# A change to a kernel

A Trainium2 kernel in Tile. Each change is traced through the code before it is run; then its result is given, and at the end why.

## The inputs

From the reference program:

~~~python
kernel_name = 'mk_adj_preln_d2_adj_512_32636e'
def setup_inputs(seed: int = 0):
    np.random.seed(seed)
    _w = jnp.asarray
    def _rec_inputs():
        import jax
        import jax.numpy as jnp
        _gk = jax.random.key(seed)
        x = 7.22e-05 + 1 * jax.random.normal(jax.random.fold_in(_gk, 1), (64, 256, 512), jnp.float32)
        _w = (1.0 + jnp.arange(256, dtype=jnp.float32)) ** -0.5
        _w = _w / _w.mean()
        _pij = jnp.clip(0.015625 * _w[:, None] * _w[None, :], 0.0, 1.0)
        _a = jax.random.uniform(jax.random.fold_in(_gk, 2), (256, 256)) < _pij
        _a = jnp.logical_or(_a, jnp.eye(256, dtype=bool))
        adj = _a.astype(jnp.int32)
        return x, adj
    x, adj = _rec_inputs()
    def _L0_gnn_setup():
        import jax, jax.numpy as jnp
        import numpy as np
        B, N, D = (8, 2048, 512)
        NEG_SLOPE = 0.2
        key = jax.random.key(seed)
        k1, k2, k3, k4, k5 = jax.random.split(key, 5)
        x = jax.random.normal(k1, (B, N, D), dtype=jnp.float32)
        adj = jax.random.randint(k2, (N, N), 0, 2, dtype=jnp.int32)
        adj = jnp.maximum(adj, jnp.eye(N, dtype=jnp.int32))
        W = jax.random.normal(k3, (D, D), dtype=jnp.float32) * (1.0 / np.sqrt(D))
        a_src = jax.random.normal(k4, (D,), dtype=jnp.float32) * (1.0 / np.sqrt(D))
        a_dst = jax.random.normal(k5, (D,), dtype=jnp.float32) * (1.0 / np.sqrt(D))
        return {'x': x, 'adj': adj, 'W': W, 'a_src': a_src, 'a_dst': a_dst}
    _L0_gnn_all = _L0_gnn_setup()
    _L0_gnn_in = {k: v for k, v in _L0_gnn_all.items() if k in ('W', 'a_src', 'a_dst', )}
    del _L0_gnn_all
    def _L1_gnn_setup():
        import jax, jax.numpy as jnp
        import numpy as np
        D_MODEL = 512
        NUM_HEADS = 8
        D_HEAD = D_MODEL // NUM_HEADS
        B, N = (4, 2048)
        key = jax.random.key(seed)
        ks = jax.random.split(key, 10)
        s = 1.0 / np.sqrt(D_MODEL)
        inp = {'h': jax.random.normal(ks[0], (B, N, D_MODEL), dtype=jnp.float32), 'adj': jax.random.randint(ks[1], (N, N), 0, 2, dtype=jnp.int32), 'Wq': jax.random.uniform(ks[2], (D_MODEL, D_MODEL), jnp.float32, -s, s), 'bq': jax.random.uniform(ks[3], (D_MODEL,), jnp.float32, -s, s), 'Wk': jax.random.uniform(ks[4], (D_MODEL, D_MODEL), jnp.float32, -s, s), 'bk': jax.random.uniform(ks[5], (D_MODEL,), jnp.float32, -s, s), 'Wv': jax.random.uniform(ks[6], (D_MODEL, D_MODEL), jnp.float32, -s, s), 'bv': jax.random.uniform(ks[7], (D_MODEL,), jnp.float32, -s, s), 'Wo': jax.random.uniform(ks[8], (D_MODEL, D_MODEL), jnp.float32, -s, s), 'bo': jax.random.uniform(ks[9], (D_MODEL,), jnp.float32, -s, s)}
        return inp
    _L1_gnn_all = _L1_gnn_setup()
    _L1_gnn_in = {k: v for k, v in _L1_gnn_all.items() if k in ('Wq', 'bq', 'Wk', 'bk', 'Wv', 'bv', 'Wo', 'bo', )}
    del _L1_gnn_all
    return {
        "x": x,
        "adj": adj,
        "L0_gnn_W": _L0_gnn_in["W"],
        "L0_gnn_a_src": _L0_gnn_in["a_src"],
        "L0_gnn_a_dst": _L0_gnn_in["a_dst"],
        "L1_gnn_Wq": _L1_gnn_in["Wq"],
        "L1_gnn_bq": _L1_gnn_in["bq"],
        "L1_gnn_Wk": _L1_gnn_in["Wk"],
        "L1_gnn_bk": _L1_gnn_in["bk"],
        "L1_gnn_Wv": _L1_gnn_in["Wv"],
        "L1_gnn_bv": _L1_gnn_in["bv"],
        "L1_gnn_Wo": _L1_gnn_in["Wo"],
        "L1_gnn_bo": _L1_gnn_in["bo"],
    }
~~~

## The kernel

This version passes the check below. Parts that the changes do not touch are left out, as marked.

~~~python
from contextlib import ExitStack
from functools import partial
import concourse.bass as bass
import concourse.tile as tile
from concourse import mybir
from concourse.masks import make_identity
from concourse._compat import with_exitstack
F32 = mybir.dt.float32
I32 = mybir.dt.int32
AF = mybir.ActivationFunctionType
ALU = mybir.AluOpType
AX = mybir.AxisListType
PSUM = bass.MemoryType.PSUM
P = 128
HEADS = 8
NEG_SLOPE = 0.2
EPS = 1e-5
MASKED = -3.0e38
FLOOR = -1.0e30
GB = 1
Q = 32
END = object()
# ... lines 23 to 40 left out
):
    nc = tc.nc
    B, N, D = x.shape
    NC = N // P
    DC = D // P
    NT = GB * NC
    TOK = NT * P
    G = B // GB
    DH = D // HEADS
    HD = D // 2
    SCALE = 1.0 / DH**0.5
    assert D == 512 and N == 256 and B % GB == 0 and DH == 64
    const = ctx.enter_context(tc.tile_pool(name="const", bufs=1))
    dram = ctx.enter_context(tc.tile_pool(name="dram", bufs=1, space=bass.MemoryType.DRAM))
    x_rows = x.rearrange("b n d -> (b n) d")
    out_rows = out.rearrange("b n d -> (b n) d")
    def load_row(t, src):
        nc.gpsimd.dma_start(t, bass.AP(tensor=src.tensor, offset=src.offset, ap=[[0, P], [1, D]]))
    def load_col(t, src):
        nc.gpsimd.dma_start(t, src.rearrange("(c p) -> p c", p=P))
    ident = const.tile([P, P], F32, tag="ident", name="ident")
    make_identity(nc, ident)
    ones = const.tile([P, P], F32, tag="ones", name="ones")
    nc.gpsimd.memset(ones, 1.0)
    half = const.tile([P, 2, Q], F32, tag="half", name="half")
# ... lines 66 to 68 left out
    minus_half = const.tile([P, NT], F32, tag="minus_half", name="minus_half")
    nc.gpsimd.memset(minus_half, -0.5)
    bo_b = const.tile([P, D], F32, tag="bo_b", name="bo_b")
    cols = {
        nm: const.tile([P, DC], F32, tag=f"{nm}_c", name=f"{nm}_c") for nm in ("bv", "bq", "bk")
    }
    def token_stats(mv, x_t, nm, small):
        st = small.tile([P, 6], F32, tag="st", name=f"st{nm}")
        nc.vector.bn_stats(st, x_t)
        nc.vector.bn_aggr(mv, st)
    def inverse_std(mv, nm, small):
        ve = small.tile([P, NT], F32, tag="ve", name=f"ve{nm}")
        nc.vector.tensor_scalar_add(ve, mv[:, :, 1], EPS)
        rstd = small.tile([P, NT], F32, tag="rstd", name=f"rstd{nm}")
        nc.gpsimd.tensor_tensor(rstd, ve, minus_half, op=ALU.pow)
        return rstd
    def norm_stats(xt, nm, small):
        mv = small.tile([P, NT, 2], F32, tag="mv", name=f"mv{nm}")
        for t in range(NT):
            token_stats(mv[:, t, :], xt[:, t, :], f"{nm}_{t}", small)
        return mv, inverse_std(mv, nm, small)
    def project_rows(dst, hT, w_t, t):
        for c in range(DC):
            nc.tensor.matmul(
                dst, hT[:, c, t * P : (t + 1) * P], w_t[:, c, :], start=(c == 0), stop=(c == DC - 1)
            )
    def project_T(dst, hT, w_t, e):
        for c in range(DC):
            nc.tensor.matmul(
                dst, w_t[:, c, e * P : (e + 1) * P], hT[:, c, :], start=(c == 0), stop=(c == DC - 1)
            )
    flag = const.tile([1, 1], I32, tag="flag", name="flag")
    def bounded():
        weights = ctx_b.enter_context(tc.tile_pool(name="weights", bufs=1))
        big = ctx_b.enter_context(tc.tile_pool(name="big", bufs=1))
        work = ctx_b.enter_context(tc.tile_pool(name="work", bufs=1))
        small = ctx_b.enter_context(tc.tile_pool(name="small", bufs=3))
        ps_mm = ctx_b.enter_context(tc.tile_pool(name="ps_mm", bufs=8, space=PSUM))
        def bank(shape, name):
            return ps_mm.tile(shape, F32, tag="mm", name=name)
        B11, B21, B22, T1, T2, T3, T4N = range(7)
        def load_w(src, name):
            t = weights.tile([P, DC, D], F32, tag=name, name=name)
            nc.sync.dma_start(t, src.rearrange("(c p) e -> p c e", p=P))
            return t
        def load_quarters(src, name):
            wt = weights.tile([P, 7, DC // 2, HD], F32, tag=name, name=name)
            for slot, i, j in ((B11, 0, 0), (B21, 1, 0), (B22, 1, 1), (T3, 0, 1)):
                nc.sync.dma_start(wt[:, slot, :, :], quarter_of(src, i, j))
            return wt
        def quarter_of(src, i, j):
            return src[i * HD : (i + 1) * HD, j * HD : (j + 1) * HD].rearrange(
                "(c p) e -> p c e", p=P
            )
        def combine_w(wt):
            nc.vector.tensor_sub(wt[:, T1], wt[:, T3], wt[:, B11])
            nc.vector.tensor_sub(wt[:, T2], wt[:, B22], wt[:, T1])
            nc.vector.tensor_sub(wt[:, T3], wt[:, B22], wt[:, T3])
            nc.vector.tensor_sub(wt[:, T4N], wt[:, B21], wt[:, T2])
        def combine(a, name):
            s = work.tile([P, 4, DC // 2, P], F32, tag=name[0], name="_".join(name))
            nc.vector.tensor_add(s[:, 0], a(1, 0), a(1, 1))
            nc.vector.tensor_sub(s[:, 1], s[:, 0], a(0, 0))
            nc.vector.tensor_sub(s[:, 2], a(0, 0), a(1, 0))
            nc.vector.tensor_sub(s[:, 3], a(0, 1), s[:, 1])
            return s
        def products(a, s, name, product, read):
            plan = (
                (a(0, 0), B11),
                (s[:, 1], T2),
                (a(0, 1), B21),
                (s[:, 2], T3),
                (s[:, 0], T1),
                (a(1, 1), T4N),
                (s[:, 3], B22),
            )
            for n, (left, slot) in enumerate(plan):
                ps = bank([P, D], f"{name}_{n}")
                product(ps, left, slot)
                read(n, ps)
                yield
        def add_up(n, ps, dst, s2):
            if n == 1:
                nc.vector.tensor_add(s2, dst(0, 0), ps)
# ... lines 153 to 161 left out
            elif n == 6:
                nc.vector.tensor_add(dst(0, 1), dst(0, 1), ps)
        def product_rows(wt, dst, left, slot):
            for c in range(2):
                nc.tensor.matmul(
                    dst[:, 0:HD], left[:, c, :], wt[:, slot, c, :], start=c == 0, stop=c == 1
                )
        def product_cols(wts, dst, left, slot):
            for n, wt in enumerate(wts):
                for e in range(2):
                    at = (2 * n + e) * P
                    for c in range(2):
                        nc.tensor.matmul(
                            dst[:, at : at + P], wt[:, slot, c, e * P : (e + 1) * P], left[:, c, :],
                            start=c == 0, stop=c == 1,
                        )
        xts = {}
        def load_group(g):
            xt = big.tile([P, NT, D], F32, tag="x", name=f"x_{g}", bufs=6)
            nc.sync.dma_start(
                xt, x_rows[g * TOK : (g + 1) * TOK, :].rearrange("(t p) d -> p t d", p=P)
            )
            xts[g] = xt
        load_group(0)
        w_sb = load_w(w, "w_sb")
        a_rows = [work.tile([P, D], F32, tag=f"aT{j}", name=f"a_row_{j}", bufs=2 - j) for j in range(2)]
        load_row(a_rows[0], a_src)
        load_row(a_rows[1], a_dst)
        adj_sb = work.tile([P, NC, N], I32, tag="e1", name="adj_sb", bufs=2)
        nc.gpsimd.dma_start(adj_sb, adj.rearrange("(c p) m -> p c m", p=P))
        load_group(1)
        wq_sb = load_quarters(wqT, "wq_sb")
        wk_sb = load_quarters(wkT, "wk_sb")
        load_group(2)
        wo_sb = load_w(woT, "wo_sb")
        wv_sb = load_quarters(wvT, "wv_sb")
        for nm, src in (("bv", bv), ("bq", bq), ("bk", bk)):
            load_col(cols[nm], src)
        load_row(bo_b, bo)
        wa = [weights.tile([P, D], F32, tag=f"wa_{j}", name=f"wa_{j}") for j in range(2)]
        maskT = weights.tile([P, NC, N], F32, tag="maskT", name="maskT")
        def node_weights():
            wa_c = weights.tile([P, 2, DC], F32, tag="wa_c", name="wa_c")
            for c in range(DC):
                for j in range(2):
                    junk = work.tile([P, D], F32, tag="junk", name=f"junk_a_{j}_{c}")
                    nc.vector.scalar_tensor_tensor(
                        junk, w_sb[:, c, :], 1.0, a_rows[j], op0=ALU.mult, op1=ALU.mult,
                        accum_out=wa_c[:, j, c : c + 1],
                    )
            for j in range(2):
                pa = bank([P, D], f"pwa_{j}")
                for c in range(DC):
                    nc.tensor.transpose(
                        pa[:, c * P : (c + 1) * P], wa_c[:, j, c : c + 1].to_broadcast([P, P]), ident
                    )
                (nc.vector.tensor_copy if j else nc.scalar.copy)(wa[j], pa)
        def edge_mask():
            adj_f = work.tile([P, NC, N], F32, tag="em", name="adj_f", bufs=2)
            nc.vector.tensor_scalar(adj_f, adj_sb, 0.0, None, op0=ALU.not_equal)
            pm = bank([P, NC, N], "pmask")
            for m in range(NC):
                for c in range(NC):
                    nc.tensor.transpose(
                        pm[:, m, c * P : (c + 1) * P], adj_f[:, c, m * P : (m + 1) * P], ident
                    )
            nc.scalar.copy(maskT, pm)
        bias0 = weights.tile([P, 4], F32, tag="bias0", name="bias0")
        bias10 = weights.tile([P, 4], F32, tag="bias10", name="bias10")
        def prepare_qk():
            for n, col in enumerate((cols["bq"], cols["bk"])):
                nc.vector.tensor_copy(bias0[:, 2 * n : 2 * n + 2], col[:, 0:2])
                nc.vector.tensor_sub(bias10[:, 2 * n : 2 * n + 2], col[:, 2:4], col[:, 0:2])
            combine_w(wq_sb)
            combine_w(wk_sb)
        def output_bias():
            pb = bank([P, D], "pbias")
            for c in range(DC):
                nc.tensor.matmul(
                    pb,
                    cols["bv"][:, c : c + 1].to_broadcast([P, P]),
                    wo_sb[:, c, :],
                    start=(c == 0),
                    stop=(c == DC - 1),
                )
            nc.vector.tensor_add(bo_b, pb, bo_b)
        def constants():
            def whole(wt, src, nm):
                b12 = work.tile([P, DC // 2, HD], F32, tag="b12", name=f"b12_{nm}", bufs=2)
                nc.gpsimd.dma_start(b12, quarter_of(src, 0, 1))
                return ((wt[:, B11], b12), (wt[:, B21], wt[:, B22]))
            ok = weights.tile([P, 2 * DC + 5], F32, tag="ok", name="ok")
            diag = weights.tile([P, P], F32, tag="diag", name="diag")
# ... lines 255 to 257 left out
            rows = weights.tile([P, 2 * DC], F32, tag="rows", name="rows")
            for n in range(2):
                w_q = whole((wq_sb, wk_sb)[n], (wqT, wkT)[n], "qk"[n])
                pgs = [bank([P, P], f"pgram_{n}_{e}") for e in range(DC)]
                for e in range(DC):
# ... lines 263 to 266 left out
                gms = [
                    work.tile([P, P], F32, tag="gram", name=f"gram_{n}_{e}", bufs=DC) for e in range(DC)
# ... lines 269 to 276 left out
                gms = [
                    work.tile([P, P], F32, tag="gram", name=f"gram2_{n}_{e}", bufs=DC)
# ... lines 279 to 287 left out
                for e in range(DC):
                    j = n * DC + e
                    ab = work.tile([P, P], F32, tag="gabs", name=f"gabs_{j}")
# ... lines 291 to 293 left out
            junk = work.tile([P, D], F32, tag="junk", name="junk_b")
            sq = weights.tile([P, 4], F32, tag="sq", name="sq")
# ... lines 296 to 300 left out
            for j, src in enumerate((bq, bk)):
                row = work.tile([1, D], F32, tag="b12", name=f"brow_{j}", bufs=2)
# ... lines 303 to 310 left out
            big_v = weights.tile([P, 1], F32, tag="big_v", name="big_v")
            wv_q = whole(wv_sb, wvT, "v")
            svs = weights.tile([P, 2 * DC], F32, tag="svs", name="svs")
            for c in range(DC):
                for j in range(2):
                    sqv = work.tile([P, HD], F32, tag="junk", name=f"sqv_{c}_{j}")
# ... lines 317 to 321 left out
                yield
            nc.vector.tensor_reduce(big_v, svs, AX.X, ALU.add)
            nc.vector.tensor_scalar(
                ok[:, 2 * DC + 4 : 2 * DC + 5], big_v, 1.0e8, None, op0=ALU.is_le
            )
            okm = weights.tile([P, 1], F32, tag="okm", name="okm")
            nc.vector.tensor_reduce(okm, ok, AX.X, ALU.min)
            yield
            pk = bank([1, 1], "pok")
            nc.tensor.matmul(pk, okm, ones[:, 0:1], start=True, stop=True)
            nc.vector.tensor_scalar(flag, pk, P - 0.5, None, op0=ALU.is_lt)
        nodes, edges, sums0, lefts, norms, qkv, vs, outs = {}, {}, {}, {}, {}, {}, {}, {}
        def normalize0(g):
            xt = xts[g]
            mv, rstd = norm_stats(xt, f"0_{g}", small)
            nmr = small.tile([P, NT], F32, tag="nmr", name=f"nmr_{g}")
            yield
            nc.vector.scalar_tensor_tensor(
                nmr, mv[:, :, 0], -1.0, rstd, op0=ALU.mult, op1=ALU.mult
            )
            h = big.tile([P, NT, D], F32, tag="h", name=f"h_{g}", bufs=2)
            es = small.tile([P, NT], F32, tag="es", name=f"es_{g}")
            ed = small.tile([P, NT], F32, tag="ed", name=f"ed_{g}")
            for t in range(NT):
                nc.scalar.activation(
                    h[:, t, :], xt[:, t, :], AF.Relu, bias=nmr[:, t : t + 1], scale=rstd[:, t : t + 1]
                )
            yield
            for t in range(NT):
                for dst, a in ((es, 0), (ed, 1)):
                    junk = work.tile([P, D], F32, tag="junk", name=f"junk_{g}_{t}")
                    nc.vector.scalar_tensor_tensor(
                        junk, h[:, t, :], 1.0, wa[a], op0=ALU.mult, op1=ALU.mult,
                        accum_out=dst[:, t : t + 1],
                    )
            edl = small.tile([P, NT], F32, tag="edl", name=f"edl_{g}")
            nc.vector.tensor_scalar_mul(edl, ed, NEG_SLOPE)
            nodes[g] = h, es, ed, edl
            yield
        def weights0(g):
# ... lines 362 to 367 left out
            e1 = work.tile([P, NC, N], F32, tag="e1", name=f"e1_{g}", bufs=2)
            e2 = work.tile([P, NC, N], F32, tag="e2", name=f"e2_{g}")
            for m in range(NC):
                nc.scalar.activation(e1[:, m, :], pe, AF.Exp, bias=ed[:, m : m + 1])
                nc.scalar.activation(
                    e2[:, m, :], pe, AF.Exp, bias=edl[:, m : m + 1], scale=NEG_SLOPE
                )
            yield
            nc.vector.tensor_max(e1, e1, e2)
            em = work.tile([P, NC, N], F32, tag="em", name=f"em_{g}", bufs=2)
            nc.vector.tensor_mul(em, e1, maskT)
            esum = work.tile([P, N], F32, tag="esum", name=f"esum_{g}")
            nc.vector.tensor_add(esum, em[:, 0, :], em[:, 1, :])
            edges[g] = em, esum
            yield
        def aggregate0(g):
            h = nodes.pop(g)[0]
            em, esum = edges.pop(g)
            uT = big.tile([P, DC, TOK], F32, tag="uT", name=f"uT_{g}")
            for dp in range(0, DC, 2):
                pu = bank([P, 2, N], f"pu_{g}_{dp}")
                for d in range(2):
                    for m in range(NC):
                        nc.tensor.matmul(
                            pu[:, d, :],
                            h[:, m, (dp + d) * P : (dp + d + 1) * P],
                            em[:, m, :],
                            start=(m == 0),
                            stop=(m == NC - 1),
                        )
                nc.scalar.copy(uT[:, dp : dp + 2, :], pu)
                yield
            rs = small.tile([P, NT], F32, tag="rs", name=f"rs_{g}")
            ps = bank([P, NT], f"ps_{g}")
            for t in range(NT):
                nc.tensor.matmul(
                    ps[:, t : t + 1], esum[:, t * P : (t + 1) * P], ones[:, 0:1], start=True, stop=True
                )
            yield
            nc.vector.tensor_scalar_max(rs, ps, 1e-38)
            nc.vector.reciprocal(rs, rs)
            sums0[g] = uT, rs
            yield
        def project_half(dst, left, w_t, t, n):
            for c in (2 * n, 2 * n + 1):
                nc.tensor.matmul(
                    dst, left(c, t), w_t[:, c, :], start=(c == 0), stop=(c == DC - 1)
                )
        def transform0(g):
            xt = xts[g]
            uT, rs = sums0.pop(g)
            def left(c, t):
                return uT[:, c, t * P : (t + 1) * P]
            for t in range(NT):
                po = bank([P, D], f"po0_{g}_{t}")
                project_half(po, left, w_sb, t, 0)
                yield
                project_half(po, left, w_sb, t, 1)
                nc.vector.scalar_tensor_tensor(
                    xt[:, t, :], po, rs[:, t : t + 1], xt[:, t, :], op0=ALU.mult, op1=ALU.add
                )
                yield
        def normalize1(g):
            xt = xts[g]
            mv = small.tile([P, NT, 2], F32, tag="mv", name=f"mv1_{g}")
            for t in range(NT):
                token_stats(mv[:, t, :], xt[:, t, :], f"1_{g}_{t}", small)
                if t == 0:
                    yield
            rstd = inverse_std(mv, f"1_{g}", small)
            yield
            nmr = small.tile([P, NT], F32, tag="nmr1", name=f"nmr1_{g}")
            nc.vector.scalar_tensor_tensor(
                nmr, mv[:, :, 0], -1.0, rstd, op0=ALU.mult, op1=ALU.mult
            )
            norms[g] = big.tile([P, NT, D], F32, tag="xn", name=f"xn_{g}")
            for t in range(NT):
                nc.scalar.activation(
                    norms[g][:, t, :], xt[:, t, :], AF.Identity,
                    bias=nmr[:, t : t + 1], scale=rstd[:, t : t + 1],
                )
            yield
        def transpose1(g):
            xn = norms.pop(g)
            hT = big.tile([P, DC, TOK], F32, tag="hT", name=f"hT_{g}")
            def a(t, j):
                return hT[:, 2 * j : 2 * j + 2, t * P : (t + 1) * P]
# ... lines 455 to 464 left out
        def project_qk(g):
            a, s = lefts[g]
            halves = [
                big.tile([P, 4, TOK], F32, tag=f"qk{j}", name=f"qk{j}_{g}")
                for j in range(2)
            ]
            s2 = work.tile([P, 4, P], F32, tag="s2", name=f"s2_{g}")
            def dst(i, j):
                return halves[j][:, :, i * P : (i + 1) * P]
            def read(n, ps):
                ps = ps.rearrange("p (c n) -> p c n", c=4)
                if n == 0:
                    for c in range(4):
                        nc.scalar.activation(
                            dst(0, 0)[:, c, :], ps[:, c, :], AF.Identity, bias=bias0[:, c : c + 1]
                        )
                elif n == 4:
                    p5 = work.tile([P, 4, P], F32, tag="p5", name=f"p5_{g}")
                    for c in range(4):
                        nc.scalar.activation(
                            p5[:, c, :], ps[:, c, :], AF.Identity, bias=bias10[:, c : c + 1]
                        )
                    ps = p5
                add_up(n, ps, dst, s2)
            qkv[g] = halves
            yield from products(a, s, f"pqk_{g}", partial(product_cols, (wq_sb, wk_sb)), read)
        def project_v(g):
            a, s = lefts.pop(g)
            v = [big.tile([P, NT, HD], F32, tag=f"v{j}", name=f"v{j}_{g}") for j in range(2)]
            s2 = work.tile([P, HD], F32, tag="s2v", name=f"s2v_{g}")
            vs[g] = v
            def dst(i, j):
                return v[j][:, i, :]
            def read(n, ps):
                if n == 0:
                    nc.scalar.copy(dst(0, 0), ps[:, 0:HD])
                add_up(n, ps[:, 0:HD], dst, s2)
            yield from products(a, s, f"pv_{g}", partial(product_rows, wv_sb), read)
        def attention(g):
# ... lines 504 to 506 left out
            def scores(e):
                ex = work.tile([P, 2, NC, N], F32, tag="ex", name=f"ex_{g}_{e}", bufs=2)
# ... lines 509 to 523 left out
            def masks(e, ex):
                for r in range(2):
                    nc.vector.tensor_mul(ex[:, r, :, :], ex[:, r, :, :], maskT)
                sm = work.tile([P, 2, N], F32, tag="sm", name=f"sm_{g}_{e}", bufs=4)
                nc.vector.tensor_add(sm, ex[:, :, 0, :], ex[:, :, 1, :])
                return sm
            def values(j, pair):
# ... lines 531 to 543 left out
                aT.append(work.tile([P, 2, N], F32, tag=f"aT{j}", name=f"aT{j}_{g}", bufs=2 - j))
# ... lines 545 to 564 left out
            rc = work.tile([P, N], F32, tag="rc", name=f"rc_{g}")
            nc.vector.reciprocal(rc, psm)
            rb = work.tile([P, DC, N], F32, tag="rb", name=f"rb_{g}")
            for e in range(DC):
                for r in range(2):
# ... lines 570 to 575 left out
                    )
            outs[g] = aT, rb
            yield
        def scale(g):
            aT, rb = outs.pop(g)
            for j in range(2):
                nc.vector.tensor_mul(aT[j], aT[j], rb[:, 2 * j : 2 * j + 2, :])
            outs[g] = aT
            yield
        def output(g):
            xt = xts.pop(g)
            aT = outs.pop(g)
            def left(c, t):
                return aT[c // 2][:, c % 2, t * P : (t + 1) * P]
            for t in range(NT):
                po = bank([P, D], f"po1_{g}_{t}")
                project_half(po, left, wo_sb, t, 0)
                yield
                project_half(po, left, wo_sb, t, 1)
                nc.vector.tensor_add(xt[:, t, :], po, xt[:, t, :])
                row = (g * NT + t) * P
                nc.sync.dma_start(out_rows[row : row + P, :], xt[:, t, :])
                yield
        def load(g):
            load_group(g)
            yield
        running = {}
        def step(stage, g):
            if 0 <= g < G:
                if (stage, g) not in running:
                    running[stage, g] = stage(g)
                next(running[stage, g])
        def steps(*todo):
            for stage, g in todo:
                step(stage, g)
        side = constants()
        def aside(n=1):
            for _ in range(n):
                next(side, END)
        K, V, W, O = (project_qk, 0), (project_v, 0), (transform0, 1), (output, -2)
        N0, E0, U0, N1, X1 = (
            (normalize0, 2), (weights0, 2), (aggregate0, 2), (normalize1, 1), (transpose1, 1)
        )
        A, A_OLD = (attention, 0), (attention, -1)
        second = [
            W, N1, E0, K, W, W, N1, A_OLD, A, N1, E0, A, V, A, V, V, V, V, U0, V, V,
            X1, U0, X1, U0, X1, U0, A, A, (scale, -1),
        ]
        period = [(load, 3), A_OLD, K, A_OLD, O, K, O, N0, K, O, N0, K, O, N0, K, W, K] + second
        last = [A_OLD, A_OLD, A_OLD, O, O, O, O, (scale, -1)]
        steps((normalize0, 0), (normalize0, 0))
        node_weights()
        edge_mask()
        steps((normalize0, 0), (weights0, 0))
        aside()
        steps((normalize0, 1), (weights0, 0), (aggregate0, 0), (aggregate0, 0))
        prepare_qk()
        steps((aggregate0, 0), (aggregate0, 0), (normalize0, 1), (transform0, 0), (transform0, 0))
        steps((normalize1, 0), (transform0, 0), (transform0, 0), (normalize1, 0))
        aside(2)
        step(normalize1, 0)
        aside()
        output_bias()
        steps((transpose1, 0), (transpose1, 0), (transpose1, 0))
        first = [
            (load, 3), K, (normalize0, 1), K, (weights0, 1), K, N0, K, (weights0, 1), N0, K,
            (aggregate0, 1), (aggregate0, 1), N0, K, (aggregate0, 1), (aggregate0, 1), W,
        ]
        for i in range(G + 2):
            for n, (stage, ahead) in enumerate(last if i == G else period if i else first + second):
                g = i + ahead
                if i == 0 and ahead == 1 and stage in (normalize0, weights0, aggregate0):
                    g = 1
                if i == 0 and n == len(first):
                    combine_w(wv_sb)
                step(stage, g)
                if i and n % 2:
                    aside()
        assert next(side, END) is END
        for gen in running.values():
            assert next(gen, END) is END
    def general():
        big = ctx_g.enter_context(tc.tile_pool(name="gbig", bufs=1))
        work = ctx_g.enter_context(tc.tile_pool(name="gwork", bufs=2))
        small = ctx_g.enter_context(tc.tile_pool(name="gsmall", bufs=2))
        ps_mm = ctx_g.enter_context(tc.tile_pool(name="gps_mm", bufs=2, space=PSUM))
        ps_tr = ctx_g.enter_context(tc.tile_pool(name="gps_tr", bufs=2, space=PSUM))
        ps_sc = ctx_g.enter_context(tc.tile_pool(name="gps_sc", bufs=2, space=PSUM))
        whole = {}
        for nm, src in (("w", w), ("wq", wqT), ("wk", wkT), ("wv", wvT), ("wo", woT)):
            whole[nm] = big.tile([P, DC, D], F32, tag=f"g{nm}", name=f"g{nm}")
            nc.sync.dma_start(whole[nm], src.rearrange("(c p) e -> p c e", p=P))
        adj_sb = big.tile([P, NC, N], I32, tag="gadj", name="gadj")
        nc.gpsimd.dma_start(adj_sb, adj.rearrange("(c p) m -> p c m", p=P))
        bqs_c = big.tile([P, DC], F32, tag="gbqs", name="gbqs")
        nc.vector.tensor_scalar_mul(bqs_c, cols["bq"], SCALE)
        a_src_b = big.tile([P, D], F32, tag="a_src_b", name="a_src_b")
        a_dst_b = big.tile([P, D], F32, tag="a_dst_b", name="a_dst_b")
        for t, src in ((a_src_b, a_src), (a_dst_b, a_dst)):
# ... lines 675 to 677 left out
        mbias = big.tile([P, NC, N], F32, tag="mbias", name="mbias")
        nc.vector.tensor_scalar(mbias, adj_sb, 0.0, MASKED, op0=ALU.is_equal, op1=ALU.mult)
        def normed_T(xt, nm):
            mv, rstd = norm_stats(xt, nm, small)
            hT = big.tile([P, DC, TOK], F32, tag="ghT", name=f"ghT{nm}")
            for t in range(NT):
                xn = work.tile([P, D], F32, tag="gxn", name=f"gxn{nm}_{t}")
# ... lines 685 to 688 left out
                pt = ps_tr.tile([P, DC, P], F32, tag="gtr", name=f"gpt{nm}_{t}")
# ... lines 690 to 693 left out
        def numerators(z, nm, floor):
            nmx = small.tile([P, 1], F32, tag="gnmx", name=f"gnmx{nm}")
            nc.vector.tensor_reduce(nmx, z, AX.X, ALU.max)
            nc.vector.tensor_scalar(nmx, nmx, FLOOR, -1.0, op0=ALU.max, op1=ALU.mult)
            pr = work.tile([P, N], F32, tag="gpr", name=f"gpr{nm}")
            sm = small.tile([P, 1], F32, tag="gsm", name=f"gsm{nm}")
# ... lines 700 to 702 left out
            rc = small.tile([P, 1], F32, tag="grc", name=f"grc{nm}")
            nc.vector.reciprocal(rc, sm)
            pp = ps_tr.tile([P, NC, P], F32, tag="gtr", name=f"gpp{nm}")
            for m in range(NC):
                nc.tensor.transpose(pp[:, m, :], pr[:, m * P : (m + 1) * P], ident)
            pT = work.tile([P, NC, P], F32, tag="gpT", name=f"gpT{nm}")
            nc.vector.tensor_copy(pT, pp)
            return pT, rc
        with tc.For_i(0, G * TOK, TOK) as at:
            xt = big.tile([P, NT, D], F32, tag="gx", name="gx")
# ... lines 713 to 716 left out
            wh = big.tile([P, NT, D], F32, tag="gwh", name="gwh")
            es = small.tile([P, NT], F32, tag="ges", name="ges")
            ed = small.tile([P, NT], F32, tag="ged", name="ged")
            for t in range(NT):
                pw = ps_mm.tile([P, D], F32, tag="gmm", name=f"gpw_{t}")
                project_rows(pw, hT, whole["w"], t)
                nc.scalar.copy(wh[:, t, :], pw)
                for dst, a in ((ed, a_dst_b), (es, a_src_b)):
                    junk = work.tile([P, D], F32, tag="gjunk", name=f"gjunk_{t}")
# ... lines 726 to 729 left out
            for b in range(GB):
                per = ps_tr.tile([P, N], F32, tag="gtr", name=f"gper_{b}")
# ... lines 732 to 736 left out
                for c in range(NC):
                    t = b * NC + c
                    z = work.tile([P, N], F32, tag="gz", name=f"gz_{t}")
# ... lines 740 to 744 left out
                    po = ps_mm.tile([P, D], F32, tag="gmm", name=f"gpo0_{t}")
# ... lines 746 to 753 left out
            qT = big.tile([P, DC, TOK], F32, tag="gqT", name="gqT")
            kT = big.tile([P, DC, TOK], F32, tag="gkT", name="gkT")
            v = big.tile([P, NT, D], F32, tag="gv", name="gv")
            for e in range(DC):
                pq = ps_mm.tile([P, TOK], F32, tag="gmm", name=f"gpq_{e}")
# ... lines 759 to 762 left out
                pk = ps_mm.tile([P, TOK], F32, tag="gmm", name=f"gpk_{e}")
                project_T(pk, hT, whole["wk"], e)
                nc.vector.tensor_scalar_add(kT[:, e, :], pk, cols["bk"][:, e : e + 1])
            for t in range(NT):
                pv = ps_mm.tile([P, D], F32, tag="gmm", name=f"gpv_{t}")
                project_rows(pv, hT, whole["wv"], t)
                nc.scalar.copy(v[:, t, :], pv)
            for t in range(NT):
                b, c = divmod(t, NC)
                nc.vector.tensor_add(xt[:, t, :], xt[:, t, :], bo_b)
                av = work.tile([P, D], F32, tag="gav", name=f"gav_{t}")
                for h in range(HEADS):
                    e, r = divmod(h, 2)
                    rows = slice(r * DH, (r + 1) * DH)
                    psc = ps_sc.tile([P, N], F32, tag="gsc", name=f"gpsc_{t}_{h}")
# ... lines 778 to 784 left out
                    z = work.tile([P, N], F32, tag="gz", name=f"gz1_{t}_{h}")
                    nc.vector.tensor_add(z, psc, mbias[:, c, :])
                    pT, rc = numerators(z, f"1_{t}_{h}", None)
                    pav = ps_sc.tile([P, DH], F32, tag="gav", name=f"gpav_{t}_{h}")
# ... lines 789 to 797 left out
                pa = ps_tr.tile([P, DC, P], F32, tag="gtr", name=f"gpa_{t}")
                for c in range(DC):
                    nc.tensor.transpose(pa[:, c, :], av[:, c * P : (c + 1) * P], ident)
                aT = work.tile([P, DC, P], F32, tag="gaT", name=f"gaT_{t}")
                nc.scalar.copy(aT, pa)
                po = ps_mm.tile([P, D], F32, tag="gmm", name=f"gpo1_{t}")
                project_rows(po, aT, whole["wo"], 0)
                nc.vector.tensor_add(xt[:, t, :], po, xt[:, t, :])
            nc.sync.dma_start(
                out_rows[bass.ds(at, TOK), :].rearrange("(t p) d -> p t d", p=P), xt
            )
    with ExitStack() as ctx_b:
        engines = {
            mybir.EngineType.PE, mybir.EngineType.DVE, mybir.EngineType.Activation,
            mybir.EngineType.SP,
        }
        with tc.manual_schedule(engines=engines):
            bounded()
    flag_dram = dram.tile([1, 1], I32, tag="flag_dram", name="flag_dram")
    nc.sync.dma_start(flag_dram, flag)
    unproven = nc.values_load(flag_dram[0:1, 0:1], min_val=0, max_val=1)
    with tc.If(unproven > 0):
        with ExitStack() as ctx_g:
            general()
_INS = [
# ... lines 823 to 825 left out
_TRANSPOSED = {"L1_gnn_Wq", "L1_gnn_Wk", "L1_gnn_Wv", "L1_gnn_Wo"}
def kernel(**inputs):
# ... lines 828 to 834 left out
    for name in _INS:
# ... lines 836 to 838 left out
        args.append(nc.dram_tensor(f"in_{name}_dram", a.shape, _mybir.dt.from_np(a.dtype), kind="ExternalInput").ap())
    shape = _np.asarray(inputs["x"]).shape
    args.append(nc.dram_tensor("out_0_dram", shape, _mybir.dt.float32, kind="ExternalOutput").ap())
# ... lines 842 to 846 left out
~~~

## The check

Each version is built for the chip and then run in the instruction-level simulator with its race detector on. The run must end, and the outputs must be finite and agree with the reference within bounds. A version can fail by a data race, a semaphore race, a deadlock, NaN or inf, wrong values, a read of memory that it has not written, or a refusal by the build. The simulator fills memory that was never written with NaN and refuses most reads of bytes that still belong to an earlier tile. Tile gives a tile its slot at its first write; tiles of one tag take their slots in the order in which the code first writes them, while other ready work may be reordered; a deadlock over slots is found when the kernel is built.

## Change 1, to the kernel above

~~~diff
--- before.py
+++ after.py
@@ -76,9 +76,9 @@
         st = small.tile([P, 6], F32, tag="st", name=f"st{nm}")
         nc.vector.bn_stats(st, x_t)
         nc.vector.bn_aggr(mv, st)
-    def inverse_std(mv, nm, small):
+    def inverse_std(var, nm, small, scale=1.0):
         ve = small.tile([P, NT], F32, tag="ve", name=f"ve{nm}")
-        nc.vector.tensor_scalar_add(ve, mv[:, :, 1], EPS)
+        nc.vector.tensor_scalar(ve, var, scale, EPS, op0=ALU.mult, op1=ALU.add)
         rstd = small.tile([P, NT], F32, tag="rstd", name=f"rstd{nm}")
         nc.gpsimd.tensor_tensor(rstd, ve, minus_half, op=ALU.pow)
         return rstd
@@ -86,7 +86,7 @@
         mv = small.tile([P, NT, 2], F32, tag="mv", name=f"mv{nm}")
         for t in range(NT):
             token_stats(mv[:, t, :], xt[:, t, :], f"{nm}_{t}", small)
-        return mv, inverse_std(mv, nm, small)
+        return mv, inverse_std(mv[:, :, 1], nm, small)
     def project_rows(dst, hT, w_t, t):
         for c in range(DC):
             nc.tensor.matmul(
@@ -107,10 +107,6 @@
         def bank(shape, name):
             return ps_mm.tile(shape, F32, tag="mm", name=name)
         B11, B21, B22, T1, T2, T3, T4N = range(7)
-        def load_w(src, name):
-            t = weights.tile([P, DC, D], F32, tag=name, name=name)
-            nc.sync.dma_start(t, src.rearrange("(c p) e -> p c e", p=P))
-            return t
         def load_quarters(src, name):
             wt = weights.tile([P, 7, DC // 2, HD], F32, tag=name, name=name)
             for slot, i, j in ((B11, 0, 0), (B21, 1, 0), (B22, 1, 1), (T3, 0, 1)):
@@ -127,10 +123,10 @@
             nc.vector.tensor_sub(wt[:, T4N], wt[:, B21], wt[:, T2])
         def combine(a, name):
             s = work.tile([P, 4, DC // 2, P], F32, tag=name[0], name="_".join(name))
-            nc.vector.tensor_add(s[:, 0], a(1, 0), a(1, 1))
-            nc.vector.tensor_sub(s[:, 1], s[:, 0], a(0, 0))
-            nc.vector.tensor_sub(s[:, 2], a(0, 0), a(1, 0))
-            nc.vector.tensor_sub(s[:, 3], a(0, 1), s[:, 1])
+            nc.gpsimd.tensor_tensor(s[:, 0], a(1, 0), a(1, 1), op=ALU.add)
+            nc.gpsimd.tensor_tensor(s[:, 1], s[:, 0], a(0, 0), op=ALU.subtract)
+            nc.gpsimd.tensor_tensor(s[:, 2], a(0, 0), a(1, 0), op=ALU.subtract)
+            nc.gpsimd.tensor_tensor(s[:, 3], a(0, 1), s[:, 1], op=ALU.subtract)
             return s
         def products(a, s, name, product, read):
             plan = (
@@ -183,17 +179,20 @@
             )
             xts[g] = xt
         load_group(0)
-        w_sb = load_w(w, "w_sb")
+        w_c = [big.tile([P, 2, D], F32, tag=tag, name=f"w_{tag}") for tag in ("hT", "xn")]
+        for i in range(2):
+            nc.sync.dma_start(w_c[i], w[i * HD : (i + 1) * HD, :].rearrange("(c p) e -> p c e", p=P))
         a_rows = [work.tile([P, D], F32, tag=f"aT{j}", name=f"a_row_{j}", bufs=2 - j) for j in range(2)]
         load_row(a_rows[0], a_src)
         load_row(a_rows[1], a_dst)
         adj_sb = work.tile([P, NC, N], I32, tag="e1", name="adj_sb", bufs=2)
         nc.gpsimd.dma_start(adj_sb, adj.rearrange("(c p) m -> p c m", p=P))
         load_group(1)
+        w_sb = load_quarters(w, "w_sb")
         wq_sb = load_quarters(wqT, "wq_sb")
         wk_sb = load_quarters(wkT, "wk_sb")
         load_group(2)
-        wo_sb = load_w(woT, "wo_sb")
+        wo_sb = load_quarters(woT, "wo_sb")
         wv_sb = load_quarters(wvT, "wv_sb")
         for nm, src in (("bv", bv), ("bq", bq), ("bk", bk)):
             load_col(cols[nm], src)
@@ -206,7 +205,7 @@
                 for j in range(2):
                     junk = work.tile([P, D], F32, tag="junk", name=f"junk_a_{j}_{c}")
                     nc.vector.scalar_tensor_tensor(
-                        junk, w_sb[:, c, :], 1.0, a_rows[j], op0=ALU.mult, op1=ALU.mult,
+                        junk, w_c[c // 2][:, c % 2, :], 1.0, a_rows[j], op0=ALU.mult, op1=ALU.mult,
                         accum_out=wa_c[:, j, c : c + 1],
                     )
             for j in range(2):
@@ -234,22 +233,24 @@
                 nc.vector.tensor_sub(bias10[:, 2 * n : 2 * n + 2], col[:, 2:4], col[:, 0:2])
             combine_w(wq_sb)
             combine_w(wk_sb)
+        def whole(wt, src, nm):
+            b12 = work.tile([P, DC // 2, HD], F32, tag="b12", name=f"b12_{nm}", bufs=2)
+            nc.gpsimd.dma_start(b12, quarter_of(src, 0, 1))
+            return ((wt[:, B11], b12), (wt[:, B21], wt[:, B22]))
         def output_bias():
+            wo_q = whole(wo_sb, woT, "o")
             pb = bank([P, D], "pbias")
-            for c in range(DC):
-                nc.tensor.matmul(
-                    pb,
-                    cols["bv"][:, c : c + 1].to_broadcast([P, P]),
-                    wo_sb[:, c, :],
-                    start=(c == 0),
-                    stop=(c == DC - 1),
-                )
+            for j in range(2):
+                for c in range(DC):
+                    nc.tensor.matmul(
+                        pb[:, j * HD : (j + 1) * HD],
+                        cols["bv"][:, c : c + 1].to_broadcast([P, P]),
+                        wo_q[c // 2][j][:, c % 2, :],
+                        start=(c == 0),
+                        stop=(c == DC - 1),
+                    )
             nc.vector.tensor_add(bo_b, pb, bo_b)
         def constants():
-            def whole(wt, src, nm):
-                b12 = work.tile([P, DC // 2, HD], F32, tag="b12", name=f"b12_{nm}", bufs=2)
-                nc.gpsimd.dma_start(b12, quarter_of(src, 0, 1))
-                return ((wt[:, B11], b12), (wt[:, B21], wt[:, B22]))
             ok = weights.tile([P, 2 * DC + 5], F32, tag="ok", name="ok")
             diag = weights.tile([P, P], F32, tag="diag", name="diag")
             nc.vector.memset(diag, 0.0)
@@ -326,22 +327,34 @@
             )
             okm = weights.tile([P, 1], F32, tag="okm", name="okm")
             nc.vector.tensor_reduce(okm, ok, AX.X, ALU.min)
-            yield
+            for _ in range(12):
+                yield
             pk = bank([1, 1], "pok")
             nc.tensor.matmul(pk, okm, ones[:, 0:1], start=True, stop=True)
             nc.vector.tensor_scalar(flag, pk, P - 0.5, None, op0=ALU.is_lt)
         nodes, edges, sums0, lefts, norms, qkv, vs, outs = {}, {}, {}, {}, {}, {}, {}, {}
         def normalize0(g):
             xt = xts[g]
-            mv, rstd = norm_stats(xt, f"0_{g}", small)
-            nmr = small.tile([P, NT], F32, tag="nmr", name=f"nmr_{g}")
-            yield
-            nc.vector.scalar_tensor_tensor(
-                nmr, mv[:, :, 0], -1.0, rstd, op0=ALU.mult, op1=ALU.mult
-            )
             h = big.tile([P, NT, D], F32, tag="h", name=f"h_{g}", bufs=2)
             es = small.tile([P, NT], F32, tag="es", name=f"es_{g}")
             ed = small.tile([P, NT], F32, tag="ed", name=f"ed_{g}")
+            nmean = small.tile([P, NT], F32, tag="nmean", name=f"nmean_{g}")
+            ssq = small.tile([P, NT], F32, tag="ssq", name=f"ssq_{g}")
+            for t in range(NT):
+                nc.scalar.activation(
+                    h[:, t, :], xt[:, t, :], AF.Copy, accum_out=nmean[:, t : t + 1]
+                )
+            nc.vector.tensor_scalar_mul(nmean, nmean, -1.0 / D)
+            yield
+            for t in range(NT):
+                nc.scalar.activation(
+                    h[:, t, :], xt[:, t, :], AF.Square, bias=nmean[:, t : t + 1],
+                    accum_out=ssq[:, t : t + 1],
+                )
+            rstd = inverse_std(ssq, f"0_{g}", small, 1.0 / D)
+            yield
+            nmr = small.tile([P, NT], F32, tag="nmr", name=f"nmr_{g}")
+            nc.vector.tensor_mul(nmr, nmean, rstd)
             for t in range(NT):
                 nc.scalar.activation(
                     h[:, t, :], xt[:, t, :], AF.Relu, bias=nmr[:, t : t + 1], scale=rstd[:, t : t + 1]
@@ -375,9 +388,9 @@
             yield
             nc.vector.tensor_max(e1, e1, e2)
             em = work.tile([P, NC, N], F32, tag="em", name=f"em_{g}", bufs=2)
-            nc.vector.tensor_mul(em, e1, maskT)
+            nc.gpsimd.tensor_tensor(em, e1, maskT, op=ALU.mult)
             esum = work.tile([P, N], F32, tag="esum", name=f"esum_{g}")
-            nc.vector.tensor_add(esum, em[:, 0, :], em[:, 1, :])
+            nc.gpsimd.tensor_tensor(esum, em[:, 0, :], em[:, 1, :], op=ALU.add)
             edges[g] = em, esum
             yield
         def aggregate0(g):
@@ -406,27 +419,29 @@
             yield
             nc.vector.tensor_scalar_max(rs, ps, 1e-38)
             nc.vector.reciprocal(rs, rs)
-            sums0[g] = uT, rs
-            yield
-        def project_half(dst, left, w_t, t, n):
-            for c in (2 * n, 2 * n + 1):
-                nc.tensor.matmul(
-                    dst, left(c, t), w_t[:, c, :], start=(c == 0), stop=(c == DC - 1)
-                )
+            def a(t, j):
+                return uT[:, 2 * j : 2 * j + 2, t * P : (t + 1) * P]
+            sums0[g] = a, combine(a, ("us", str(g))), rs
+            yield
+        def spread(ps, shape):
+            return ps[:, 0:HD].unsqueeze(1).to_broadcast(shape)
         def transform0(g):
-            xt = xts[g]
-            uT, rs = sums0.pop(g)
-            def left(c, t):
-                return uT[:, c, t * P : (t + 1) * P]
-            for t in range(NT):
-                po = bank([P, D], f"po0_{g}_{t}")
-                project_half(po, left, w_sb, t, 0)
-                yield
-                project_half(po, left, w_sb, t, 1)
+            a, s, rs = sums0.pop(g)
+            xt = xts[g].rearrange("p t (j d) -> p t j d", j=2)
+            def add(i, j, ps):
+                dst = xt[:, i, :, :] if j is None else xt[:, i, j, :]
+                src = spread(ps, [P, 2, HD]) if j is None else ps[:, 0:HD]
                 nc.vector.scalar_tensor_tensor(
-                    xt[:, t, :], po, rs[:, t : t + 1], xt[:, t, :], op0=ALU.mult, op1=ALU.add
-                )
-                yield
+                    dst, src, rs[:, i : i + 1], dst, op0=ALU.mult, op1=ALU.add
+                )
+            where = (
+                ((0, None), (1, None)), ((1, None), (0, 1)), ((0, 0),), ((1, None),), ((1, 1), (0, 1)),
+                ((1, 0),), ((0, 1),),
+            )
+            def read(n, ps):
+                for i, j in where[n]:
+                    add(i, j, ps)
+            yield from products(a, s, f"po0_{g}", partial(product_rows, w_sb), read)
         def normalize1(g):
             xt = xts[g]
             mv = small.tile([P, NT, 2], F32, tag="mv", name=f"mv1_{g}")
@@ -434,7 +449,7 @@
                 token_stats(mv[:, t, :], xt[:, t, :], f"1_{g}_{t}", small)
                 if t == 0:
                     yield
-            rstd = inverse_std(mv, f"1_{g}", small)
+            rstd = inverse_std(mv[:, :, 1], f"1_{g}", small)
             yield
             nmr = small.tile([P, NT], F32, tag="nmr1", name=f"nmr1_{g}")
             nc.vector.scalar_tensor_tensor(
@@ -580,22 +595,27 @@
             aT, rb = outs.pop(g)
             for j in range(2):
                 nc.vector.tensor_mul(aT[j], aT[j], rb[:, 2 * j : 2 * j + 2, :])
-            outs[g] = aT
+            def a(t, j):
+                return aT[j][:, :, t * P : (t + 1) * P]
+            outs[g] = a, combine(a, ("as", str(g)))
             yield
         def output(g):
             xt = xts.pop(g)
-            aT = outs.pop(g)
-            def left(c, t):
-                return aT[c // 2][:, c % 2, t * P : (t + 1) * P]
-            for t in range(NT):
-                po = bank([P, D], f"po1_{g}_{t}")
-                project_half(po, left, wo_sb, t, 0)
-                yield
-                project_half(po, left, wo_sb, t, 1)
-                nc.vector.tensor_add(xt[:, t, :], po, xt[:, t, :])
+            a, s = outs.pop(g)
+            quarters = xt.rearrange("p t (j d) -> p (t j) d", j=2)
+            where = (
+                quarters, quarters[:, 1:4, :], quarters[:, 0:1, :], quarters[:, 2:4, :],
+                quarters[:, 1:4:2, :], quarters[:, 2:3, :], quarters[:, 1:2, :],
+            )
+            def store(t):
                 row = (g * NT + t) * P
                 nc.sync.dma_start(out_rows[row : row + P, :], xt[:, t, :])
-                yield
+            def read(n, ps):
+                dst = where[n]
+                nc.vector.tensor_add(dst, spread(ps, [P, dst.shape[1], HD]), dst)
+                if n >= 5:
+                    store(6 - n)
+            yield from products(a, s, f"po1_{g}", partial(product_rows, wo_sb), read)
         def load(g):
             load_group(g)
             yield
@@ -618,28 +638,33 @@
         )
         A, A_OLD = (attention, 0), (attention, -1)
         second = [
-            W, N1, E0, K, W, W, N1, A_OLD, A, N1, E0, A, V, A, V, V, V, V, U0, V, V,
-            X1, U0, X1, U0, X1, U0, A, A, (scale, -1),
+            E0, K, O, A_OLD, A, E0, W, W, W, V, W, W, V, W, W, N1, N1, V, N1, A, V, A,
+            U0, V, V, U0, V, X1, X1, X1, U0, U0, A, A, (scale, -1),
         ]
-        period = [(load, 3), A_OLD, K, A_OLD, O, K, O, N0, K, O, N0, K, O, N0, K, W, K] + second
-        last = [A_OLD, A_OLD, A_OLD, O, O, O, O, (scale, -1)]
-        steps((normalize0, 0), (normalize0, 0))
+        period = [
+            (load, 3), A_OLD, K, A_OLD, O, K, N0, O, K, N0, O, K, N0, O, K, O, N0, K, O,
+        ] + second
+        last = [A_OLD, A_OLD, A_OLD, O, O, O, O, O, O, O, (scale, -1)]
+        steps((normalize0, 0), (normalize0, 0), (normalize0, 0))
         node_weights()
         edge_mask()
         steps((normalize0, 0), (weights0, 0))
         aside()
-        steps((normalize0, 1), (weights0, 0), (aggregate0, 0), (aggregate0, 0))
+        steps((normalize0, 1), (weights0, 0), (normalize0, 1), (aggregate0, 0), (aggregate0, 0))
+        combine_w(w_sb)
+        steps((aggregate0, 0), (aggregate0, 0), (normalize0, 1))
+        steps((transform0, 0), (transform0, 0), (transform0, 0))
         prepare_qk()
-        steps((aggregate0, 0), (aggregate0, 0), (normalize0, 1), (transform0, 0), (transform0, 0))
-        steps((normalize1, 0), (transform0, 0), (transform0, 0), (normalize1, 0))
+        steps((transform0, 0), (transform0, 0), (transform0, 0), (transform0, 0))
+        steps((normalize1, 0), (normalize1, 0))
         aside(2)
         step(normalize1, 0)
         aside()
         output_bias()
         steps((transpose1, 0), (transpose1, 0), (transpose1, 0))
         first = [
-            (load, 3), K, (normalize0, 1), K, (weights0, 1), K, N0, K, (weights0, 1), N0, K,
-            (aggregate0, 1), (aggregate0, 1), N0, K, (aggregate0, 1), (aggregate0, 1), W,
+            (load, 3), K, (normalize0, 1), K, (weights0, 1), K, N0, K, (weights0, 1), N0, K, N0,
+            (aggregate0, 1), (aggregate0, 1), N0, K, (aggregate0, 1), (aggregate0, 1),
         ]
         for i in range(G + 2):
             for n, (stage, ahead) in enumerate(last if i == G else period if i else first + second):
@@ -648,6 +673,8 @@
                     g = 1
                 if i == 0 and n == len(first):
                     combine_w(wv_sb)
+                if i == 1 and n == 8:
+                    combine_w(wo_sb)
                 step(stage, g)
                 if i and n % 2:
                     aside()
@@ -809,7 +836,7 @@
     with ExitStack() as ctx_b:
         engines = {
             mybir.EngineType.PE, mybir.EngineType.DVE, mybir.EngineType.Activation,
-            mybir.EngineType.SP,
+            mybir.EngineType.SP, mybir.EngineType.Pool,
         }
         with tc.manual_schedule(engines=engines):
             bounded()
~~~

### Trace

**Step 1. Inventory.**
- `inverse_std` takes a variance and a scale; `norm_stats` follows.
- `load_w` goes. `combine` moves to Pool.
- `w_c` borrows `big` tags `hT` and `xn`. `w_sb` and `wo_sb` become seven-slot tiles.
- `whole` is hoisted. `output_bias` uses quarters and a `b12` tile.
- `constants` gains yields before `pok`.
- `normalize0` takes its statistics on ScalarE, with `nmean` and `ssq`.
- `em` and `esum` move to Pool.
- `aggregate0`/`transform0` and `scale`/`output` use seven products, with tags `us` and `as`.
- The schedule lists change, `combine_w` is called for `w_sb` and `wo_sb`, and Pool joins `manual_schedule`.

**Step 2. Statistics.** `Copy` gives the row sum, and `tensor_scalar_mul(nmean, nmean, -1.0 / D)` gives the negative mean. `Square` with bias `nmean` sums (x−mean)². `ve = ssq/512 + EPS`, then the power −0.5. `nmr = nmean*rstd` equals the old −mean·rstd. The Trainium skill's ScalarE page allows an accumulator output and a per-partition bias on an ACTIVATE. The three writes of `h` are ordered by Tile. `normalize1` and `norm_stats` pass `mv[:, :, 1]` with scale 1, so their values are unchanged.

**Step 3. First weights.** `w_c[i]` is [128,2,512], 4 KiB, as are `hT` and `xn`. Row block c sits at `w_c[c // 2][:, c % 2, :]`, as read. Could `xn_0` or `hT_0` need the slot before its release? `node_weights()` comes before `normalize1(0)` step 3 and `transpose1(0)`, so the last reader precedes both.

**Step 4. Algebra.** The plan is P0=A11·B11, P1=S2·T2, P2=A12·B21, P3=S3·T3, P4=S1·T1, P5=A22·(B21−T2), P6=S4·B22. The targets needed are C11=P0+P2, C12=P0+P1+P4+P6, C21=P0+P1+P3+P5, C22=P0+P1+P3+P4. `where` in `transform0` names all four; then row 1 and (0,1); (0,0); row 1; (1,1) and (0,1); (1,0); (0,1). These match. In `output`, index 2t+j gives 0:4, 1:4, 0, 2:4, {1,3}, 2, 1, the same sets. `store(6 - n)` sends row 1 after P5 and row 0 after P6; each row is complete by then. Scaling by `rs[:, i : i + 1]` is linear, so applying it per product is sound. Sums mix unnormalised rows i and i+128; the scale of `es` and the degree ratio should cost only a few fp32 digits.

**Step 5. Operands.** `spread` is one PSUM input with step 0; the other tensor is SBUF `xt`, so only one PSUM tensor enters. Width 256 fits a bank. Every operand of the operations moved to Pool (`uT`, `hT`, `aT`, `s`, `e1`, `maskT`, `em`, `esum`) is an SBUF tile, so the skill's rule that GpSimd cannot access PSUM holds. The two halves of `pb` are consecutive groups: the second `start` clears bits, not data, and the first group is closed.

**Step 6. Do the generators overrun?** `step` uses bare `next`, and the end asserts exhaustion, so counts must equal yields.
- Output: 6 in the period head, 1 in `second`: 7.
- K: 6+1=7; in `first`, 6+1.
- W: 7 in `second`; prologue 3+4.
- V: 7.
- N0: 4 in the head against four yields; group 0 takes 3+1, group 1 takes 3+1, group 2 four in `first`.
- N1 3, E0 2, U0 4, X1 3.
- Attention: 5 A and 3 A_OLD, as before.
- `last`: three A_OLD, seven O, one scale; i=65 supplies seven O for group 63.

All agree. The twelve extra yields of `constants` are absorbed by about 27 asides per iteration.

**Step 7. Single-buffer tags.**
- `us` for i+2 is written at the fourth U0, after all seven W of i+1. `uT` is first rewritten at the first U0, also after those W.
- `as` is written by `scale(i-1)` at the end, after the last O of i−2.
- `aT1` of i−2 is last read at P5, the sixth O; attention(i−1) step 8 follows. Its steps 6 and 7 keep their place before the O's. The exact write of `aT1` is left out.
- `hT`: the seventh V precedes the first X1.
- `esum` of i+2 follows `aggregate0(i+1)`.
- `x`: groups i−2 to i+3 fill six slots; the last store of i−3 precedes `load` of i+3.
- `h`, now claimed one step earlier, reuses the slot of group i, which is already aggregated.
- V starts after one A. A_OLD, the last reader of the earlier `v`, still comes first.

**Step 8. Pool in program order.** Could a Pool DMA block behind `b12`? `constants` finishes the quarter tile of one n before fetching the next, as far as the printed loop shows, so `b12_o` has the second of two slots, and its readers follow at once. Every Pool operation waits only on instructions emitted earlier. Tile supplies the waits the skill demands between Pool instructions.

**Step 9. Banks.** The new products hold no bank across a yield; the old `po` tiles did. Pressure falls. Banks that `attention` and `constants` hold across hidden yields cannot be counted.

**Step 10. Before-read.** `combine_w(w_sb)` precedes `transform0(0)`. `combine_w(wo_sb)` at i=1 precedes `output(0)` at i=2. `output_bias` reads B11, B21 and B22, which combining never alters, and a freshly loaded `b12_o` in place of T3.

**Step 11. Space, bytes per partition.** `weights` is about 78,700 (five tiles of 14,336 among them), `big` 57,344, visible `work` about 65,000 counting `us`, `as` and the transpose's `s`, and `small` with `const` about 4,700. The sum is near 205,700 against about 212,800, leaving about 7 KiB. Hidden tags could take some of it.

**Step 12. Forecast.** No fault was reached. The riskiest new access is P5's read of single-buffered `aT1` in `output`; the A_OLD placed after the last `O` in `second` closes it on the printed lines. What remains is the unseen space, the bank use, and the builder's view of the broadcast and strided operands. The expected result is a pass.

Verdict before the run: it passes the check (chance of passing: 79 in 100).

### Result

The version passed the check.

## Why change 1 passed

A near version read memory that it had not written, or went out of bounds:

~~~text
RuntimeError: Attempt to read data for sbuf tensor wo_sb_126 (id: 26) accessed memory that's uninitialized
~~~

From that version to this one:

~~~diff
--- before.py
+++ after.py
@@ -674,4 +674,6 @@
                 if i == 0 and n == len(first):
                     combine_w(wv_sb)
+                if i == 1 and n == 8:
+                    combine_w(wo_sb)
                 step(stage, g)
                 if i and n % 2:
~~~

The easiest place to break is the seven-slot `wo_sb`. `load_quarters` writes only `B11`, `B21`, `B22` and `T3` by DMA; `combine_w` alone writes `T1`, `T2` and `T4N`, and turns `T3` from quarter (0,1) into B22−B12. `output` multiplies by all seven through `products`.

The line `if i == 1 and n == 8:` with `combine_w(wo_sb)` fills them in time. `O` is `(output, -2)`, so at i = 0 and 1 `step` skips it; `output(0)` first runs at i = 2.

The near version lacks just that call, and its run stopped on a read of uninitialized bytes in `wo_sb_126`. The message names the tensor, not the reader. Likely it is the second product, `(s[:, 1], T2)`, since the first reads the loaded `B11`. The deciding rule, that most reads of unwritten SBUF are refused, this one among them, comes from the check and the message.

Combining late does not spoil `output_bias`: it reads `B11`, `B21`, `B22` and its own `b12_o`, none of which `combine_w` alters. The sums in `where` match the seven products for each quarter, and row 1 is stored after n = 5, row 0 after n = 6, when each is complete. A chip was not run.

The trace in hindsight. The forecast was right. Step 10 decided it: it puts `combine_w(wo_sb)` at i=1 before `output(0)` at i=2, the very line the near version lacks. It did not say which slots would stay unwritten, and the last step ranked `aT1` as riskier.

One count in step 6 is false: `for _ in range(12):` replaces one `yield`, so `constants` gains eleven yields, not twelve; its conclusion stands. The other recounts agree: 7 `O`, 7 `K`, 7 `W`, 7 `V`, 27 asides per period of 54 entries, `big` 57,344 bytes, visible `work` 65,024.

Steps 7, 8, 9 and 11 lean on left-out lines of `attention` and `constants`, and step 4's precision remark is a guess. The pass settles space, operand legality, bank use and accuracy for this build and these inputs only.

To carry over. When a weight tile moves from a plain load to one whose loader fills only some slots, list the slots that each reader takes and find the call that writes the rest before the first reader the schedule really runs. Check too that earlier readers do not need the slot this call overwrites.
